# A change to a kernel

A Trainium2 kernel in raw Bass. Each change is traced through the code before it is run; then its result is given, and at the end why.

## The inputs

From the reference program:

~~~python
kernel_name = 'mk_conv_attn_hybrid_d2_conv_nchw96_f8f633'
~~~

The reference program's inputs, by name, type and shape:

~~~text
x: float32 [8, 96, 64, 64]
L0_conv_ln1_g: float32 [96]
L0_conv_ln1_b: float32 [96]
L0_conv_skip_scale: float32 [96]
L0_conv_ln2_g: float32 [96]
L0_conv_ln2_b: float32 [96]
L0_conv_skip_scale2: float32 [96]
L0_conv_in_proj_w: float32 [384, 96]
L0_conv_conv2d_w: float32 [192, 1, 3, 3]
L0_conv_conv2d_b: float32 [192]
L0_conv_x_proj_w: float32 [4, 38, 192]
L0_conv_dt_projs_w: float32 [4, 192, 6]
L0_conv_dt_projs_b: float32 [4, 192]
L0_conv_A_logs: float32 [768, 16]
L0_conv_Ds: float32 [768]
L0_conv_out_norm_g: float32 [192]
L0_conv_out_norm_b: float32 [192]
L0_conv_out_proj_w: float32 [96, 192]
L0_conv_cab_w1: float32 [32, 96, 3, 3]
L0_conv_cab_b1: float32 [32]
L0_conv_cab_w2: float32 [96, 32, 3, 3]
L0_conv_cab_b2: float32 [96]
L0_conv_ca_w1: float32 [3, 96, 1, 1]
L0_conv_ca_b1: float32 [3]
L0_conv_ca_w2: float32 [96, 3, 1, 1]
L0_conv_ca_b2: float32 [96]
L1_attn_Wqkv: float32 [96, 288]
L1_attn_bqkv: float32 [288]
L1_attn_Wff: float32 [96, 96]
L1_attn_bff: float32 [96]
L1_ffn_W1: float32 [384, 96]
L1_ffn_b1: float32 [384]
L1_ffn_W2: float32 [96, 384]
L1_ffn_b2: float32 [96]
~~~

## The kernel

This version passes the check below. Parts that the changes do not touch are left out, as marked.

~~~python
import concourse.bass as bass
import numpy as np
from concourse import mybir
from contextlib import ExitStack
F32 = mybir.dt.float32
BF16 = mybir.dt.bfloat16
F16 = mybir.dt.float16
F8 = mybir.dt.float8e5
ALU = mybir.AluOpType
ACT = mybir.ActivationFunctionType
AX_X = mybir.AxisListType.X
NB, C, H, W = 8, 96, 64, 64
L = H * W
DI = 2 * C
DA = 128
DR = DI - DA
NS = 16
RANK = 6
XR3 = 3 * (RANK + 2 * NS)
NDIR = 4
# ... lines 21 to 23 left out
GROUPS = 32
# ... lines 25 to 30 left out
CH = 512
NCH = L // CH
RPC = CH // W
# ... lines 34 to 42 stand in the diff
CRING = 4
BRING = 2
SUMS_AT = ((11,), (12,), (13,), (14,), (15,), (), (0,), (1,), (2,), (3,), (4,), (5,), (6, 7), (8,), (9,), (10,))
OWN_FROM = 6
B_AHEAD = 4
POOLED = (2, 5, 7, 10, 13, 15)
# ... lines 49 to 55 left out
    at, cols = 0, {}
# ... lines 57 to 68 left out
    at, cols = 0, {}
# ... lines 70 to 74 left out
    at, cols = 0, {}
# ... lines 76 to 79 left out
def build(nc, x, weights, phase_weights, setup_weights, out, gate_dram, gn_dram):
# ... lines 81 to 83 left out
    x3_col, post_col = pcols["w_x3"][0], pcols["cab1"][0]
    scols, n_scols = setup_columns()
    place = [(nc.sbuf_base + 31) // 32 * 32]
    def put(name, shape, dt):
        size = int(np.prod(shape[1:])) * (4 if dt == F32 else 2 if dt in (BF16, F16) else 1)
        t = nc.alloc_sbuf_tensor_at(name, shape, dt, offset=place[0])
        place[0] += (size + 31) // 32 * 32
        return t
    wt = put("wt", [128, n_cols], F32)
    conv_w = put("conv_w", [128, 9], F32)
# ... lines 94 to 100 left out
    b1_q8 = put("b1_q8", [128, MT], F8)
    b2_q8 = put("b2_q8", [C, 1], F8)
# ... lines 103 to 109 stand in the diff
    KB16 = L * 4
    B0 = 6 * KB16
    PADB = (PAD * PAD * 4 + 31) // 32 * 32
    B1, B2, C0 = B0 + PADB, B0 + 2 * PADB, B0 + 3 * PADB
    def big(name, slot, parts=128):
        return at(name, [parts, L], F32, slot)
    def col(name, p=128, i=None):
        first, shape = cols[name]
        ap = wt[0:p, first:first + int(np.prod(shape))]
        if len(shape) == 2:
            ap = ap.rearrange("p (a b) -> p a b", a=shape[0])
        if len(shape) == 3:
            ap = ap.rearrange("p (a b c) -> p a b c", a=shape[0], b=shape[1])
        return ap if i is None else ap[:, i:i + 1]
    def phase_col(t, name, p=128):
        first, shape = pcols[name]
        first -= post_col if first >= post_col else x3_col if first >= x3_col else 0
        ap = t[0:p, first:first + int(np.prod(shape))]
        if len(shape) == 2:
            ap = ap.rearrange("p (a b) -> p a b", a=shape[0])
        if len(shape) == 3:
            ap = ap.rearrange("p (a b c) -> p a b c", a=shape[0], b=shape[1])
        return ap
    def scol(t, name, p=128):
        first, shape = scols[name]
        ap = t[0:p, first:first + int(np.prod(shape))]
# ... lines 136 to 157 stand in the diff
                    for n, where in (("hi", (B1, 4 * KB16)), ("mid", (B1 + HALF, 4 * KB16 + HALF)),
                                     ("low", (C0 + 512 + 4096, 5 * KB16))))
    ya = big("ya", 4 * KB16)
    yr = big("yr", 5 * KB16)
    KB4 = SC * 4
    scan_place = iter(range(B0, B0 + 64 * KB4, KB4))
    def scan_buf(name, ring=None):
        first = [next(scan_place) for _ in range(ring or 1)][0]
# ... lines 166 to 196 left out
    x3 = big("x3", 2 * KB16, C)
    KB1 = CH * 2
    h16 = at("h16", [128, 2, MT, CH], F16, B0)
    h16b = at("h16b", [128, 2, MT, CH], F16, B0 + 6 * KB1)
    h8 = at("h8", [128, 2, MT, CH], F8, B0 + 12 * KB1)
    y16 = at("y16", [C, 2, CH], F16, B0 + 15 * KB1)
    y16b = at("y16b", [C, 2, CH], F16, B0 + 17 * KB1)
    q1 = at("q1", [C, 2, CH], F8, B0 + 19 * KB1)
# ... lines 205 to 218 stand in the diff
        c_in_0 c_in_1 c_in_2 c_in_3 b_in_0 b_in_1
        back_in yr_mm yr_copied on_mean_mm on_centered on_squared on_var_mm on_log on_rsqrt on_unit on_affine
# ... lines 221 to 227 left out
        S = {n: ctx.enter_context(nc.semaphore(n)) for n in names}
# ... lines 229 to 231 left out
        def load_x(sp, b, nat_in, tok_in):
            sp.dma_start(x_nat[:, :], xv[bass.ds(b, 1)].rearrange("a c l -> (a c) l")).then_inc(nat_in, 16)
            with sp.Fori(0, GROUPS) as g:
                sp.dma_start(x_tok[:, bass.ds(g, 1), :].rearrange("p a c -> p (a c)"),
                             xt[bass.ds(b * GROUPS + g, 1)].rearrange("a p c -> (a p) c")).then_inc(tok_in, 16)
        with nc.Block() as block:
            @block.sync
            def _(sp):
# ... lines 240 to 254 stand in the diff
                                          scol(setup, "sel", XR3)[:, half, :].unsqueeze(2).broadcast_to([XR3, NS, 128]))
                src = scol(setup, "dt_w", XR3)
                nc.vector.tensor_copy(dt_w[:, 0, :, :], src).then_inc(S["setup_dve"], 1)
                dve.wait_ge(S["setup_dve"], 1)
                nc.vector.tensor_tensor(dt_r[:, :, :], src, dt_w[:, 0, :, :], ALU.subtract).then_inc(S["setup_dve"], 1)
# ... lines 260 to 263 left out
                nc.vector.tensor_reduce(d_sum[:, :], scol(setup, "ds"), AX_X, ALU.add).then_inc(S["setup_d"], 1)
                dve.wait_ge(S["setup_d"], 1)
                for i in range(2):
                    nc.vector.tensor_scalar(d_diag[:, i, :], col("ident"), d_sum[:, i:i + 1], None, ALU.mult)
# ... lines 268 to 272 left out
                nc.vector.tensor_copy(b1_q[:, :], b1_q8[:, :])
                nc.vector.tensor_copy(b2_q[:, :], b2_q8[:, :])
# ... lines 275 to 290 stand in the diff
        def ln_exp_tables(act):
            act.add_instruction(mybir.InstLoadActFuncSet(name=nc.get_next_instruction_name(),
                                                         act_func_set_id=LN_EXP_SET, ins=[], outs=[]))
        def sl(j):
            return slice(j * CH, (j + 1) * CH) if isinstance(j, int) else bass.ds(j * CH, CH)
        def rows(j, by=0):
            return slice(j * RPC + by, j * RPC + by + RPC) if isinstance(j, int) else bass.ds(j * RPC + by, RPC)
        def rc(ap):
            return ap.rearrange("p (r w) -> p r w", w=W)
# ... lines 300 to 304 left out
        def wait_free(eng, freed, j, slots=1):
            if j >= slots:
                eng.wait_ge(freed, j - slots + 1)
        def ln_sum(pe, j, src, ready, bank, freed, done):
            pe.wait_ge(ready, j + 1)
            wait_free(pe, freed, j)
            pe.matmul(bank[0:C, :], col("ones_c", C), src[0:C, sl(j)], start=True, stop=True).then_inc(done, 1)
        def ln_center(dve, j, src, bank, mean_mm, cen, centered):
            dve.wait_ge(mean_mm, j + 1)
            dve.tensor_tensor(cen[:, sl(j)], src[0:C, sl(j)], bank[0:C, :], ALU.subtract).then_inc(centered, 1)
# ... lines 315 to 317 left out
        def ln_root(act, j, bank, var_mm, root, logged, done, p=C):
            act.wait_ge(var_mm, j + 1)
            act.activation(root[:, sl(j)], bank[0:p, :], ACT.Ln, bias=col("eps", p)).then_inc(logged, 1)
            act.wait_ge(logged, j + 1)
            act.activation(root[:, sl(j)], root[:, sl(j)], ACT.Exp, scale=-0.5).then_inc(done, 1)
        def ln_unit(dve, j, cen, root, rooted, unit, done):
# ... lines 324 to 348 stand in the diff
                       .then_inc(S["gn_act"], 1)
                    def affine(j):
                        act.wait_ge(S["ln1_unit"], j + 1)
                        act.activation(cen1[:, sl(j)], cen1[:, sl(j)], ACT.Identity, bias=col("ln1", C, 1),
                                       scale=col("ln1", C, 0)).then_inc(S["ln1_ready"], 1)
# ... lines 354 to 361 stand in the diff
                              (3, affine), (4, z_out))
                @block.vector
                def _(dve):
                    for j in range(NCH):
                        dve.bn_stats(rs1[:, 8 * j:8 * j + 6], x_nat[:, sl(j)]).then_inc(S["gn_stats"], 1)
                    dve.wait_ge(S["gn_stats"], NCH)
                    stats = rs1[:, 0:64].rearrange("p (j s) -> p j s", s=8)[:, :, 0:6]
                    dve.bn_aggr(rs1[:, 64:66], stats).then_inc(S["gn_dve"], 1)
                    dve.wait_ge(S["mean_mm"], 1)
                    dve.tensor_tensor(rs1[:, 66:67], rs1[:, 64:65], bank["xi"][0:C, 0:1], ALU.subtract)\
                       .then_inc(S["gn_dve"], 1)
                    dve.wait_ge(S["gn_dve"], 2)
                    dve.scalar_tensor_tensor(rs1[:, 67:68], rs1[:, 66:67], rs1[:, 66:67], rs1[:, 65:66],
                                             ALU.mult, ALU.add).then_inc(S["gn_dve"], 1)
                    dve.wait_ge(S["gn_dve"], 3)
# ... lines 377 to 383 stand in the diff
                        four = lambda ap: ap.rearrange("p (g t) -> p g t", g=4)
                        scale = gn_small[:, 4 * j:4 * j + 4].unsqueeze(2).broadcast_to([C, 4, 128])
                        shift = gn_small[:, 32 + 4 * j:36 + 4 * j].unsqueeze(2).broadcast_to([C, 4, 128])
                        dve.wait_ge(S["x_turned"], j + 1)
                        dve.tensor_tensor(four(gn_t[:, sl(j)]), four(bank[f"turn{j % 2}"][0:C, :]), scale, ALU.mult)\
                           .then_inc(S["gn_scaled"], 1)
                        dve.wait_ge(S["gn_scaled"], j + 1)
                        dve.tensor_tensor(four(gn_t[:, sl(j)]), four(gn_t[:, sl(j)]), shift, ALU.add)\
                           .then_inc(S["gn_ready"], 1)
                    def x_out(j):
# ... lines 394 to 402 stand in the diff
                              (3, lambda j: ln_unit(dve, j, cen1, rs1, S["ln1_rsqrt"], cen1, S["ln1_unit"])),
                              (4, x_out))
                @block.tensor
                def _(pe):
                    pe.wait_ge(S["gn_dve"], 1)
# ... lines 408 to 419 stand in the diff
                            mm = pe.transpose(bank[f"turn{j % 2}"][0:C, q * 128:(q + 1) * 128], x_tok[:, 4 * j + q, :],
                                              col("ident"))
# ... lines 422 to 431 stand in the diff
                              (2, lambda j: ln_sum(pe, j, sq1, S["ln1_squared"], bank["var"], S["ln1_log"],
                                                   S["ln1_var_mm"])),
# ... lines 434 to 440 left out
        def to_rows(eng, o, part, g, kind):
# ... lines 442 to 444 left out
            return eng.dma_start(bc_dram[2 * g + kind, 1, :, part * (L // 2):(part + 1) * (L // 2)],
                                 xf_col[part][row:row + NS, :])
        def prep_b():
            xp_bank = [ps[2 + i // SLOTS][i % SLOTS] for i in range(2 * SLOTS)]
            with nc.Block() as block:
                @block.sync
# ... lines 451 to 458 stand in the diff
                        to_parts_dt(sp, 0, 0, g, hi).then_inc(S["parts_in"], 16)
                    sp.wait_ge(S["xp_out"], NCH)
# ... lines 461 to 463 left out
                    sp.wait_ge(S["xp_mid"], NCH)
# ... lines 465 to 467 left out
                    sp.wait_ge(S["xp_low"], NCH)
                    for g in range(2):
                        to_parts(sp, 0, 2, g, low).then_inc(S["parts_in"], 16)
                        to_parts_dt(sp, 0, 2, g, low).then_inc(S["parts_in"], 16)
                    sp.wait_ge(S["xp_out"], NCH + NCH // 2)
# ... lines 473 to 500 stand in the diff
                            pe.wait_ge(S["xp_out"], i - 2 * SLOTS + 1)
                        out_ = xp_bank[i % (2 * SLOTS)]
                        if o == 0:
                            pe.matmul(out_, w_xp[:, 0, :], ua[:, sl(j)], start=True, stop=False)
# ... lines 505 to 535 stand in the diff
                        act.copy(xf, xp_bank[i % (2 * SLOTS)][0:XROWS, :]).then_inc(S["xp_out"], 1)
                    def middle(i):
                        o, j = divmod(i, NCH)
                        act.wait_ge(S["xp_rest"], i + 1)
                        act.copy(mid[o][:, sl(j)], rest[:, i % SLOTS, :]).then_inc(S["xp_mid"], 1)
                    for i in range(2 * NCH + 1):
                        if i < 2 * NCH:
                            take(i)
                        if i > 0:
# ... lines 545 to 561 stand in the diff
                        dve.wait_ge(S["xp_out"], i + 1)
                        if i >= SLOTS:
                            dve.wait_ge(S["xp_low"], i - SLOTS + 1)
                        dve.tensor_tensor(rest[:, i % SLOTS, :], xp_bank[i % (2 * SLOTS)][0:PIECE, :],
                                          hi[o][:, sl(j)], ALU.subtract).then_inc(S["xp_rest"], 1)
                    def lowest(i):
                        o, j = divmod(i, NCH)
                        dve.wait_ge(S["xp_mid"], i + 1)
                        dve.tensor_tensor(low[o][:, sl(j)], rest[:, i % SLOTS, :], mid[o][:, sl(j)], ALU.subtract)\
                           .then_inc(S["xp_low"], 1)
# ... lines 572 to 576 left out
        def scan():
# ... lines 578 to 602 left out
            with nc.Block() as block:
                @block.sync
                def _(sp):
                    def spread_row(T, at, kind, n, dst, landed):
                        if T % 3 < 2:
                            sp.dma_start(dst, bc_dram[2 * (T // 3) + kind, T % 3, n:n + 1, span(at * SC, SC)]
                                         .broadcast_to([128, SC])).then_inc(S[landed], 16)
                        else:
                            for h in range(2):
                                sp.dma_start(dst[DR * h:DR * h + DR, :],
                                             bc_dram[2 * (T // 3) + kind, h, n:n + 1, span(at * SC, SC)]
                                             .broadcast_to([DR, SC])).then_inc(S[landed], 16)
# ... lines 615 to 630 left out
                    def late(i):
                        if i < 4:
                            to_rows(sp, 1, 1, i // 2, i % 2).then_inc(S["bc_stored"], 16)
                        else:
                            p = (i - 4) // 4
                            which = to_parts if i % 2 == 0 else to_parts_dt
                            which(sp, 1, p, i // 2 % 2, (hi, mid, low)[p]).then_inc(S["parts_in"], 16)
# ... lines 638 to 644 left out
                def _(pe):
                    pe.sem_inc(S["summed"], CREDIT)
                    def spread(T, at, bank, n):
                        first = (0, 128, 64)[T % 3]
                        own = slice(0, 3 * NS) if T == 0 else slice(0, XR3)
                        for q in range(2):
                            mm = pe.matmul(bank[:, q * CH:(q + 1) * CH], sel[own, n, first:first + 128],
                                           part_cols(at, 2 * (T // 3), q, own), start=True, stop=True)
                        return mm
                    def pre_dt(T, at):
# ... lines 655 to 657 left out
                        for q in range(2):
                            for i, (k, w) in enumerate(ways):
                                for p in range(3):
                                    mm = pe.matmul(pc[:, q * CH:(q + 1) * CH], dt_w[own, p, w, :],
                                                   part_cols(at, k, q, own), start=(i == 0 and p == 0),
                                                   stop=(i == len(ways) - 1 and p == 2))
                        mm.then_inc(S["pre_mm"], 1)
                    def add_up(g, n):
# ... lines 666 to 668 left out
                        for q in range(2):
                            mm = pe.matmul(py[:, q * CH:(q + 1) * CH], col("ident"),
                                           state[:, slot(g, n), q * CH:(q + 1) * CH],
                                           start=(n == 0), stop=False)
                        mm.then_inc(S["summed"], 1)
                        if n == NS - 1:
                            add_y(g // NSC, chunk_at(g // NSC, g % NSC)).then_inc(S["y_summed"], 1)
                    def add_y(T, at):
                        old = (ua, None, ur, ya, None, yr)[T]
                        for q in range(2):
                            o = py[:, q * CH:(q + 1) * CH]
                            if T % 3 == 1:
                                by_col = ya[:, :].rearrange("p (h w) -> p w h", w=W)[:, rows(2 * at + q), :]
                                mm = pe.matmul(rc(o), col("ident"), by_col, start=False, stop=True)
                            else:
                                mm = pe.matmul(o, d_diag[:, T // 2, :] if T in (0, 2) else col("ident"),
# ... lines 685 to 710 left out
                def _(act):
                    ln_exp_tables(act)
                    for q in ("carried", "y_taken"):
                        act.sem_inc(S[q], CREDIT)
                    def take_y(T, at, g):
# ... lines 716 to 719 left out
                        act.copy(chunk(yr if T % 3 == 2 else ya, T, at), like(py[:, :], T)).then_inc(S["y_taken"], 1)
                    def carry_on(T, g, n):
                        last = SC - 1 if T < 3 else 0
                        act.wait_ge(S["scanned"], g * NS + n + 1 + CREDIT)
                        act.copy(carry[:, n:n + 1], state[:, slot(g, n), last:last + 1]).then_inc(S["carried"], 1)
                    def softplus_abs(T, g):
                        bias = col("dt_b", 128, T)
                        act.wait_ge(S["pre_mm"], g + 1)
                        act.activation(zexp[:, :], pc[:, :], ACT.Abs, bias=bias).then_inc(S["dt_abs"], 1)
# ... lines 729 to 843 left out
                def _(pool):
                    pool.sem_inc(S["weighted"], CREDIT)
                    pool.sem_inc(S["dbu_pooled"], CREDIT)
                    def times_b(T, c, i):
# ... lines 848 to 850 left out
                        last = POOLED[i - BRING] if i >= BRING else POOLED[i - BRING] - NS
# ... lines 852 to 864 left out
        def post_a(img):
            bank = dict(zip(("yr", "on_mean", "on_var", "out", "ln2_mean", "ln2_var", "cab1_0", "cab1_1"),
                            sum(ps, [])))
            with nc.Block() as block:
# ... lines 869 to 877 left out
                def _(pe):
                    first = cols["ident"][0] + DR
                    hi_ = wt[:, first:first + 128]
                    def fold(j):
                        turned = yr[:, :].rearrange("p (w h) -> p h w", h=H)[:, rows(j), :]
# ... lines 883 to 909 left out
                    def cab1(j):
                        pe.wait_ge(S["ln2_ready"], min(j + 2, NCH))
                        wait_free(pe, S["sides_out"], j, 2)
                        for t in range(3):
                            mm = pe.matmul(bank[f"cab1_{j % 2}"][0:C, :], phase_col(post_w, "cab1", C)[:, t, :],
# ... lines 915 to 922 left out
                    def cab2(j):
                        pe.wait_ge(S["gelu_out"], min(j + 2, NCH))
                        wait_free(pe, S["cb_out"], j, 2)
                        for t in range(3):
                            mm = pe.matmul(ps[0][j % 2][0:C, :], phase_col(post_w, "cab2", C)[:, t, :],
# ... lines 928 to 937 left out
                def _(act):
# ... lines 939 to 952 left out
                    def ln2_affine(j):
                        act.wait_ge(S["ln2_unit"], j + 1)
                        act.activation(cpad[:, rows(j, 1), :], rc(cen2[:, sl(j)]), ACT.Identity,
                                       bias=col("ln2", C, 1), scale=col("ln2", C, 0)).then_inc(S["ln2_ready"], 1)
# ... lines 957 to 965 left out
                    def gelu(j):
                        act.wait_ge(S["side_mm"], j + 1)
                        for i in range(3):
                            dst, src = (slice(1, W), slice(0, W - 1)) if i == 0 else \
                                (slice(0, W), slice(0, W)) if i == 1 else (slice(0, W - 1), slice(1, W))
                            last = act.activation(hs[32 * i:32 * i + 32, rows(j, 1), dst],
# ... lines 972 to 974 left out
                    def cab2_out(j):
                        act.wait_ge(S["cab2_mm"], j + 1)
                        act.activation(cb[:, sl(j)], ps[0][j % 2][0:C, :], ACT.Identity,
                                       bias=col("cab2_b", C)).then_inc(S["cb_out"], 1)
# ... lines 979 to 983 left out
                    act.activation(small[0:C, 18:19], ps[1][1][0:C, 0:1], ACT.Sigmoid,
                                   bias=col("ca2_b", C)).then_inc(S["ca_ready"], 1)
# ... lines 986 to 992 left out
                def _(dve):
# ... lines 994 to 1026 left out
                    def sides(j):
                        dve.wait_ge(S["cab1_mm"], j + 1)
                        for i in range(3):
                            dst, src = (slice(1, W), slice(0, W - 1)) if i == 0 else \
                                (slice(0, W), slice(0, W)) if i == 1 else (slice(0, W - 1), slice(1, W))
                            last = dve.tensor_copy(rc(side[32 * i:32 * i + 32, sl(j)])[:, :, dst],
# ... lines 1033 to 1042 left out
        def post_b(img, b):
            bank = dict(zip(("t1_mean", "t1_var", "kv0", "kv1", "kvt", "m", "f"), sum(ps, [])))
            bank.update(zip(("attn", "t2_mean", "t2_var", "y", "h0", "h1", "h2"), sum(ps, [])))
            with nc.Block() as block:
# ... lines 1047 to 1057 left out
                def _(pe):
                    def kv_proj(j):
                        pe.wait_ge(S["tn_ready"], j + 1)
                        for i in (2 * j, 2 * j + 1):
                            wait_free(pe, S["kv_copied"], i, 2)
                            for q in range(2):
                                t = 2 * i + q
                                mm = pe.matmul(bank[f"kv{i % 2}"][:, q * 2 * C:(q + 1) * 2 * C],
# ... lines 1066 to 1218 left out
    def put(name, value, p0=0):
        t, (first, shape) = (wt, cols[name]) if name in cols else (wp, pcols[name]) if name in pcols else \
            (ws, scols[name])
        value = _np.asarray(value)
        t[p0:p0 + value.shape[0], first:first + int(_np.prod(shape))] = value.reshape(value.shape[0], -1)
# ... lines 1224 to 1235 left out
    ds = g["Ds"].reshape(NDIR, DI)
# ... lines 1237 to 1296 left out
    part = _np.where(row < 6 * NS, row // NS % 3, (row - 6 * NS) // RANK)
# ... lines 1298 to 1302 left out
    half_of = _np.where(row < 6 * NS, row // (3 * NS), -1)
# ... lines 1304 to 1316 left out
    gates = nc.dram_tensor("gates", (DI, L), F32, kind="Internal").ap()
# ... lines 1318 to 1321 left out
~~~

## The check

Each version is built for the chip and then run in the instruction-level simulator with its race detector on. The run must end, and the outputs must be finite and agree with the reference within bounds. A version can fail by a data race, a semaphore race, a deadlock, NaN or inf, wrong values, a read of memory that it has not written, or a refusal by the build. The simulator fills memory that was never written with NaN and refuses most reads of bytes that still belong to an earlier tile.

## Change 1, to the kernel above

~~~diff
--- before.py
+++ after.py
@@ -34,9 +34,9 @@
 SC = 1024
 NSC = L // SC
 PAD = W + 2
-CRR = 16
-CRC = CRR * W
-CONVR = H // CRR
+PE_TAPS = 5
+HH = H // 2
+POOL_ROWS = HH // 2
 SLOTS = 2
 CREDIT = 4
 RING = 7
@@ -103,7 +103,7 @@
     b1_q = put("b1_q", [128, MT], F32)
     b2_q = put("b2_q", [C, 1], F32)
     carry = put("carry", [128, NS], F32)
-    w_xp = put("w_xp", [128, 4, 128], F32)
+    w_xp = put("w_xp", [128, 5, 128], F32)
     base = place[0]
     def at(name, shape, dt, offset):
         return nc.alloc_sbuf_tensor_at(name, shape, dt, offset=base + offset)
@@ -136,22 +136,26 @@
         return ap.rearrange("p (a b) -> p a b", a=shape[0]) if len(shape) == 2 else ap
     x_tok = at("x_tok", [128, GROUPS, C], F32, B2 + 1536)
     x_nat = big("x_nat", C0 + 512, C)
-    w_in_sb = at("w_in_sb", [128, x3_col], F32, KB16)
+    w_in_sb = at("w_in_sb", [128, 128 + 3 * DR + 128], F32, KB16)
     gn_t = big("gn_t", 2 * KB16, C)
     cen1 = big("cen1", 3 * KB16, C)
     sq1 = big("sq1", 0, C)
     rs1 = big("rs1", 5 * KB16, C)
-    pad = [at(f"pad{i}", [128, PAD, PAD], F32, o) for i, o in enumerate((B0, B1))]
+    pad_a = at("pad_a", [128, PAD, PAD], F32, B0)
+    pad_r = at("pad_r", [128, HH + 2, PAD], F32, B1)
     gate_a = big("gate_a", B2)
-    gate_r = big("gate_r", 4 * KB16, DR)
+    gate_r = at("gate_r", [128, L // 2], F32, 4 * KB16)
     gn_small = at("gn_small", [C, 64], F32, C0)
-    conv_diag = at("conv_diag", [128, 9, 128], F32, C0 + 512 + 20480)
+    conv_diag = at("conv_diag", [128, PE_TAPS, 128], F32, C0 + 512 + 20480)
     rest = at("rest", [PIECE, SLOTS, CH], F32, C0 + 512)
     ua = big("ua", 0)
     ur = big("ur", KB16)
     parts = at("parts", [XR3, NDIR, L], BF16, 2 * KB16)
-    conv_acc = big("conv_acc", 5 * KB16)
     HALF = KB16 // 2
+    conv_acc = at("conv_acc", [128, SC], F32, 5 * KB16)
+    conv_tap = at("conv_tap", [128, 2, SC], F32, 5 * KB16 + SC * 4)
+    ur_rows = at("ur_rows", [128, L // 2], F32, 2 * KB16 + HALF)
+    ur_cols = at("ur_cols", [128, W, HH], F32, 3 * KB16 + HALF)
     xf_nat = big("xf_nat", B0, XROWS)
     xf_col = [at(f"xf_col{i}", [XROWS, L // 2], F32, o) for i, o in enumerate((C0 + 512 + 12288, 5 * KB16 + HALF))]
     hi, mid, low = ([at(f"{n}{i}", [PIECE, L], BF16, o) for i, o in enumerate(where)]
@@ -205,14 +209,15 @@
     setup = at("setup", [128, n_scols], F32, 0)
     dt_r = at("dt_r", [XR3, 8, 128], F32, KB16)
     w_x3_sb = at("w_x3_sb", [128, post_col - x3_col], F32, 2 * KB16)
+    w_x3_up = at("w_x3_up", [128, post_col - x3_col], F32, 3 * KB16)
     with ExitStack() as ctx:
         ps2 = [ctx.enter_context(nc.psum_tensor(f"ps{i}", [128, SC], F32)) for i in range(4)]
         ps = [[t[:, s * CH:(s + 1) * CH] for s in range(SLOTS)] for t in ps2]
         names = """w_loaded w_in_loaded post_w_loaded setup_act setup_dve setup_pool setup_d
         x_nat_in x_tok_in gn_stats gn_dve mean_mm gn_mm gn_act scales_ready x_turned gn_scaled gn_ready
         ln1_mean_mm ln1_centered ln1_squared ln1_var_mm ln1_log ln1_rsqrt ln1_unit ln1_ready pads_zero
-        xi_mm xi_out xr_mm xr_out za_mm za_out zr_mm zr_out gn_stored gates_ready gates_stored
-        conv_mm u_ready conv_r ur_ready xp_mm xp_hi xp_out xp_rest xp_mid xp_low
+        xi_mm xi_out mix_mm xr_out za_mm za_out zr_out halo_mm gn_stored gates_ready gates_stored
+        conv_mm conv_taps u_ready conv_r conv_p conv_sum ur_ready ur_in xp_mm xp_hi xp_out xp_rest xp_mid xp_low
         parts_zero bc_stored parts_in
         pre_mm dt_abs dt_relu dt_exp dt_one dt_ln dt_low dt_high delta_sum delta_ready du_ready
         b_mm decayed dbu_ready dbu_pooled scanned carried weighted summed y_summed y_taken
@@ -240,15 +245,16 @@
                 sp.dma_start(wt[:, :], weights).then_inc(S["w_loaded"], 16)
                 sp.dma_start(setup[:, :], setup_weights).then_inc(S["w_loaded"], 16)
                 sp.dma_start(w_x3_sb[:, :], phase_weights[:, x3_col:post_col]).then_inc(S["w_loaded"], 16)
+                sp.dma_start(w_x3_up[DR:128, :], phase_weights[0:DR, x3_col:post_col]).then_inc(S["w_loaded"], 16)
                 load_x(sp, 0, S["w_loaded"], S["w_loaded"])
-                sp.wait_ge(S["w_loaded"], 64 + 16 * GROUPS)
+                sp.wait_ge(S["w_loaded"], 80 + 16 * GROUPS)
             @block.scalar
             def _(act):
-                act.wait_ge(S["w_loaded"], 64 + 16 * GROUPS)
+                act.wait_ge(S["w_loaded"], 80 + 16 * GROUPS)
                 nc.scalar.activation(a_neg[:, :, :], scol(setup, "a_log"), ACT.Exp).then_inc(S["setup_act"], 1)
             @block.vector
             def _(dve):
-                dve.wait_ge(S["w_loaded"], 64 + 16 * GROUPS)
+                dve.wait_ge(S["w_loaded"], 80 + 16 * GROUPS)
                 nc.vector.tensor_copy(conv_w[:, :], scol(setup, "conv_w"))
                 for half in range(2):
                     nc.vector.tensor_copy(sel[:, :, half * 128:half * 128 + 128],
@@ -275,16 +281,16 @@
                 dve.wait_ge(S["setup_act"], 1)
                 nc.vector.tensor_scalar(a_neg[:, :, :], a_neg[:, :, :], -1.0, None, ALU.mult)
                 dve.wait_ge(S["setup_pool"], 1)
-                w3 = phase_col(w_x3_sb, "w_x3")
+                w3, w3_up = phase_col(w_x3_sb, "w_x3"), phase_col(w_x3_up, "w_x3")
                 for g in range(2):
                     for order in range(2):
-                        for i, src, lo_p, hi_p in ((order, order, 0, 128),
-                                                   (2 + order, 2, DR * order, DR * order + DR)):
+                        places = ((w3, order, order, 0, 128), (w3, 2 + order, 2, DR * order, DR * order + DR))
+                        for from_, i, src, lo_p, hi_p in places + (((w3_up, 4, 2, DR, 128),) if order == 0 else ()):
                             for to, st, first, count in ((NS * g, 2 * g, 3 * NS * order, NS),
                                                          (C_ROW + NS * g, 2 * g + 1, 3 * NS * order, NS),
                                                          (DT0 + RANK * g, 2 * g + order, 6 * NS, RANK)):
                                 nc.vector.tensor_copy(w_xp[lo_p:hi_p, i, to:to + count],
-                                                      w3[lo_p:hi_p, st, src, first:first + count])
+                                                      from_[lo_p:hi_p, st, src, first:first + count])
             @block.gpsimd
             def _(pool):
                 pool.memset(w_xp[:, :, :], 0.0).then_inc(S["setup_pool"], 1)
@@ -324,25 +330,28 @@
             dve.wait_ge(rooted, j + 1)
             dve.tensor_tensor(unit[0:C, sl(j)], cen[:, sl(j)], root[:, sl(j)], ALU.mult).then_inc(done, 1)
         def prep_a(img):
-            bank = dict(zip(("turn0", "turn1", "mean", "za", "var", "zr", "xi", "xr"), sum(ps, [])))
+            bank = dict(zip(("turn0", "turn1", "mean", "za", "var", "halo", "xi", "mix"), sum(ps, [])))
             with nc.Block() as block:
                 @block.sync
                 def _(sp):
-                    sp.dma_start(w_in_sb[:, :], phase_weights[:, 0:x3_col]).then_inc(S["w_in_loaded"], 16)
+                    for to, from_, count in ((0, 0, 128 + DR), (128 + DR, 384, DR), (128 + 2 * DR, 128, DR),
+                                             (128 + 3 * DR, 256, 128)):
+                        sp.dma_start(w_in_sb[:, to:to + count], phase_weights[:, from_:from_ + count])\
+                          .then_inc(S["w_in_loaded"], 16)
                     sp.wait_ge(S["gn_ready"], NCH)
                     sp.dma_start(gn_dram, gn_t[:, :]).then_inc(S["gn_stored"], 16)
                 @block.gpsimd
                 def _(pool):
-                    for i in range(2):
-                        pool.memset(pad[i][:, :, :], 0.0).then_inc(S["pads_zero"], 1)
-                    for t in range(9):
+                    pool.memset(pad_a[:, :, :], 0.0).then_inc(S["pads_zero"], 1)
+                    pool.memset(pad_r[:, :, :], 0.0).then_inc(S["pads_zero"], 1)
+                    for t in range(PE_TAPS):
                         pool.tensor_tensor(conv_diag[:, t, :], col("ident"), conv_w[:, t:t + 1].broadcast_to([128, 128]),
                                            ALU.mult)
                 @block.scalar
                 def _(act):
                     ln_exp_tables(act)
                     act.wait_ge(S["gn_mm"], 1)
-                    act.activation(gn_small[:, 0:32], bank["xr"][0:C, 32:64], ACT.Ln,
+                    act.activation(gn_small[:, 0:32], bank["mix"][0:C, 32:64], ACT.Ln,
                                    bias=col("eps", C)).then_inc(S["gn_act"], 1)
                     act.wait_ge(S["gn_act"], 1)
                     act.activation(gn_small[:, 0:32], gn_small[:, 0:32], ACT.Exp, scale=-0.5)\
@@ -354,8 +363,9 @@
                     def z_out(j):
                         act.wait_ge(S["za_mm"], j + 1)
                         act.copy(gate_a[:, sl(j)], bank["za"]).then_inc(S["za_out"], 1)
-                        act.wait_ge(S["zr_mm"], j + 1)
-                        act.copy(gate_r[:, sl(j)], bank["zr"][0:DR, :]).then_inc(S["zr_out"], 1)
+                        act.wait_ge(S["mix_mm"], j + 1)
+                        p = slice(DR, 128) if j < NCH // 2 else slice(0, DR)
+                        act.copy(gate_r[p, sl(j % (NCH // 2))], bank["mix"][p, :]).then_inc(S["zr_out"], 1)
                     staggered((1, lambda j: ln_square(act, j, cen1, S["ln1_centered"], sq1, S["ln1_squared"])),
                               (2, lambda j: ln_root(act, j, bank["var"], S["ln1_var_mm"], rs1, S["ln1_log"],
                                                     S["ln1_rsqrt"])),
@@ -377,7 +387,7 @@
                     dve.tensor_copy(rs1[:, 128:224], rs1[:, 64:65].broadcast_to([C, C])).then_inc(S["gn_dve"], 1)
                     dve.tensor_copy(rs1[:, 256:352], rs1[:, 67:68].broadcast_to([C, C])).then_inc(S["gn_dve"], 1)
                     dve.wait_ge(S["gn_act"], 2)
-                    dve.scalar_tensor_tensor(gn_small[:, 32:64], bank["xr"][0:C, 0:32], -1.0, gn_small[:, 0:32],
+                    dve.scalar_tensor_tensor(gn_small[:, 32:64], bank["mix"][0:C, 0:32], -1.0, gn_small[:, 0:32],
                                              ALU.mult, ALU.mult).then_inc(S["scales_ready"], 1)
                     dve.wait_ge(S["scales_ready"], 1)
                     def normalise(j):
@@ -394,9 +404,15 @@
                         if j == 0:
                             dve.wait_ge(S["pads_zero"], 2)
                         dve.wait_ge(S["xi_mm"], j + 1)
-                        dve.tensor_copy(pad[0][:, rows(j, 1), 1:W + 1], rc(bank["xi"])).then_inc(S["xi_out"], 1)
-                        dve.wait_ge(S["xr_mm"], j + 1)
-                        dve.tensor_copy(pad[1][:, rows(j, 1), 1:W + 1], rc(bank["xr"])).then_inc(S["xr_out"], 1)
+                        dve.tensor_copy(pad_a[:, rows(j, 1), 1:W + 1], rc(bank["xi"])).then_inc(S["xi_out"], 1)
+                        dve.wait_ge(S["mix_mm"], j + 1)
+                        p = slice(0, DR) if j < NCH // 2 else slice(DR, 128)
+                        dve.tensor_copy(pad_r[p, rows(j % (NCH // 2), 1), 1:W + 1], rc(bank["mix"][p, :]))\
+                           .then_inc(S["xr_out"], 1)
+                        if j == NCH // 2:
+                            dve.wait_ge(S["halo_mm"], 1)
+                            dve.tensor_copy(pad_r[DR:128, 0, 1:W + 1], bank["halo"][DR:128, 0:W])
+                            dve.tensor_copy(pad_r[0:DR, HH + 1, 1:W + 1], bank["halo"][0:DR, W:2 * W])
                     staggered((0, normalise),
                               (1, lambda j: ln_center(dve, j, gn_t, bank["mean"], S["ln1_mean_mm"], cen1,
                                                       S["ln1_centered"])),
@@ -408,12 +424,12 @@
                     pe.matmul(bank["xi"][0:C, 0:1], col("block3", C), rs1[:, 64:65], start=True, stop=True)\
                       .then_inc(S["mean_mm"], 1)
                     pe.wait_ge(S["gn_dve"], 5)
-                    pe.matmul(bank["xr"][0:C, 0:32], rs1[:, 128:224], col("groups", C), start=True, stop=True)
-                    pe.matmul(bank["xr"][0:C, 32:64], rs1[:, 256:352], col("groups", C), start=True, stop=True)\
+                    pe.matmul(bank["mix"][0:C, 0:32], rs1[:, 128:224], col("groups", C), start=True, stop=True)
+                    pe.matmul(bank["mix"][0:C, 32:64], rs1[:, 256:352], col("groups", C), start=True, stop=True)\
                       .then_inc(S["gn_mm"], 1)
                     pe.wait_ge(S["scales_ready"], 1)
-                    pe.wait_ge(S["w_in_loaded"], 16)
-                    w_in = phase_col(w_in_sb, "w_in", C)
+                    pe.wait_ge(S["w_in_loaded"], 64)
+                    w_in = w_in_sb[0:C, :]
                     def turn(j):
                         wait_free(pe, S["gn_scaled"], j, 2)
                         for q in range(4):
@@ -422,10 +438,21 @@
                         mm.then_inc(S["x_turned"], 1)
                     def in_proj(j):
                         pe.wait_ge(S["ln1_ready"], j + 1)
-                        for name, lo, hi_ in (("xi", 0, 128), ("xr", 128, 256), ("za", 256, 384), ("zr", 384, 512)):
-                            wait_free(pe, S[name + "_out"], j)
-                            pe.matmul(bank[name], w_in[:, lo:hi_], cen1[:, sl(j)], start=True, stop=True)\
-                              .then_inc(S[name + "_mm"], 1)
+                        low, up = w_in[:, 128:256], w_in[:, 128 + DR:256 + DR]
+                        wait_free(pe, S["xi_out"], j)
+                        pe.matmul(bank["xi"], w_in[:, 0:128], cen1[:, sl(j)], start=True, stop=True)\
+                          .then_inc(S["xi_mm"], 1)
+                        wait_free(pe, S["xr_out"], j)
+                        wait_free(pe, S["zr_out"], j)
+                        pe.matmul(bank["mix"], low if j < NCH // 2 else up, cen1[:, sl(j)], start=True, stop=True)\
+                          .then_inc(S["mix_mm"], 1)
+                        if j == NCH // 2:
+                            pe.matmul(bank["halo"][:, 0:W], up, cen1[:, j * CH - W:j * CH], start=True, stop=True)
+                            pe.matmul(bank["halo"][:, W:2 * W], low, cen1[:, j * CH:j * CH + W], start=True, stop=True)\
+                              .then_inc(S["halo_mm"], 1)
+                        wait_free(pe, S["za_out"], j)
+                        pe.matmul(bank["za"], w_in[:, 256 + DR:384 + DR], cen1[:, sl(j)], start=True, stop=True)\
+                          .then_inc(S["za_mm"], 1)
                     staggered((0, turn),
                               (1, lambda j: ln_sum(pe, j, gn_t, S["gn_ready"], bank["mean"], S["ln1_centered"],
                                                    S["ln1_mean_mm"])),
@@ -451,8 +478,14 @@
                 def _(sp):
                     sp.wait_ge(S["gates_ready"], NCH)
                     sp.dma_start(gate_dram[0:DA, :], gate_a[:, :]).then_inc(S["gates_stored"], 16)
-                    sp.dma_start(gate_dram[DA:DI, :], gate_r[:, :]).then_inc(S["gates_stored"], 16)
-                    sp.wait_ge(S["parts_zero"], 2)
+                    sp.dma_start(gate_dram[DA:DI, 0:L // 2], gate_r[DR:128, :]).then_inc(S["gates_stored"], 16)
+                    sp.dma_start(gate_dram[DA:DI, L // 2:L], gate_r[0:DR, :]).then_inc(S["gates_stored"], 16)
+                    sp.wait_ge(S["ur_ready"], 2)
+                    half_of = ur[DR:128, :].rearrange("p (w h) -> p w h", h=H)
+                    sp.dma_start(half_of[:, :, 0:HH], ur_cols[0:DR, :, :]).then_inc(S["ur_in"], 16)
+                    sp.dma_start(half_of[:, :, HH:H], ur_cols[DR:128, :, :]).then_inc(S["ur_in"], 16)
+                    sp.dma_start(ur[0:DR, 0:L // 2], ur_rows[0:DR, :]).then_inc(S["ur_in"], 16)
+                    sp.dma_start(ur[0:DR, L // 2:L], ur_rows[DR:128, :]).then_inc(S["ur_in"], 16)
                     sp.wait_ge(S["xp_hi"], NCH)
                     for g in range(2):
                         to_parts(sp, 0, 0, g, hi).then_inc(S["parts_in"], 16)
@@ -473,28 +506,41 @@
                     for g in range(2):
                         for kind in range(2):
                             to_rows(sp, 1, 0, g, kind).then_inc(S["bc_stored"], 16)
-                    sp.wait_ge(S["gates_stored"], 32)
+                    sp.wait_ge(S["gates_stored"], 48)
                     sp.wait_ge(S["bc_stored"], 8 * 16)
                     sp.wait_ge(S["parts_in"], 12 * 16)
                 @block.gpsimd
                 def _(pool):
-                    pool.wait_ge(S["gn_stored"], 16)
+                    def tap_times(t):
+                        tap = pad_r[:, t // 3:t // 3 + POOL_ROWS, t % 3:t % 3 + W]
+                        pool.tensor_scalar(rc(conv_tap[:, t % 2, :] if t else conv_acc[:, :]), tap,
+                                           col("conv_wr")[:, t:t + 1], None, ALU.mult).then_inc(S["conv_p"], 1)
+                    tap_times(0)
+                    tap_times(1)
+                    for t in range(1, 9):
+                        if t < 8:
+                            if t > 1:
+                                pool.wait_ge(S["conv_sum"], t - 1)
+                            tap_times(t + 1)
+                        pool.wait_ge(S["conv_p"], t + 1)
+                        pool.tensor_tensor(conv_acc[:, :], conv_acc[:, :], conv_tap[:, t % 2, :], ALU.add)\
+                            .then_inc(S["conv_sum"], 1)
+                    pool.wait_ge(S["ur_in"], 64)
+                    pool.wait_ge(S["xp_mm"], NCH)
                     for k in (1, 3):
                         pool.memset(parts[0:6 * NS, k, :], 0.0).then_inc(S["parts_zero"], 1)
                 @block.tensor
                 def _(pe):
-                    with pe.Fori(0, NCH // SLOTS) as pair_of:
+                    for i in range(NCH // SLOTS):
+                        wait_free(pe, S["u_ready"], i, 2)
                         for s in range(SLOTS):
-                            j = pair_of * SLOTS + s
-                            pe.wait_ge(S["u_ready"], j + 1)
-                            for t in range(9):
-                                mm = pe.matmul(ps[0][s], conv_diag[:, t, :],
-                                               pad[0][:, rows(j, t // 3), t % 3:t % 3 + W],
-                                               start=(t == 0), stop=(t == 8))
-                            mm.then_inc(S["conv_mm"], 1)
-                    pe.wait_ge(S["u_ready"], NCH + SLOTS)
-                    pe.wait_ge(S["ur_ready"], CONVR)
-                    for i in range(2 * NCH):
+                            j = i * SLOTS + s
+                            for t in range(PE_TAPS):
+                                mm = pe.matmul(ps[i % 2][s], conv_diag[:, t, :],
+                                               pad_a[:, rows(j, t // 3), t % 3:t % 3 + W],
+                                               start=(t == 0), stop=(t == PE_TAPS - 1))
+                        mm.then_inc(S["conv_mm"], 1)
+                    def project_a(i):
                         o, j = divmod(i, NCH)
                         if i >= 2 * SLOTS:
                             pe.wait_ge(S["xp_rest"], i - 2 * SLOTS + 1)
@@ -505,31 +551,56 @@
                         else:
                             by_col = ua[:, :].rearrange("p (h w) -> p w h", w=W)[:, rows(j), :]
                             pe.matmul(rc(out_), w_xp[:, 1, :], by_col, start=True, stop=False)
-                        pe.matmul(out_, w_xp[:, 2 + o, :], ur[:, sl(j)], start=False, stop=True)\
+                    def project_r(i):
+                        o, j = divmod(i, NCH)
+                        if i == NCH:
+                            pe.wait_ge(S["ur_in"], 64)
+                        if o == 0:
+                            weight, src = w_xp[:, 2 if j < NCH // 2 else 4, :], ur_rows[:, sl(j % (NCH // 2))]
+                        else:
+                            weight, src = w_xp[:, 3, :], ur[:, sl(j)]
+                        pe.matmul(xp_bank[i % (2 * SLOTS)], weight, src, start=False, stop=True)\
                           .then_inc(S["xp_mm"], 1)
+                    pe.wait_ge(S["u_ready"], NCH // SLOTS)
+                    pe.wait_ge(S["ur_ready"], 1)
+                    for i in range(2 * SLOTS):
+                        project_a(i)
+                    pe.wait_ge(S["ur_ready"], 2)
+                    for i in range(2 * SLOTS):
+                        project_r(i)
+                    for i in range(2 * SLOTS, 2 * NCH):
+                        project_a(i)
+                        project_r(i)
                 @block.scalar
                 def _(act):
-                    act.sem_inc(S["u_ready"], SLOTS)
-                    with act.Fori(0, NCH // SLOTS) as pair_of:
-                        for s in range(SLOTS):
-                            j = pair_of * SLOTS + s
-                            act.wait_ge(S["conv_mm"], j + 1)
-                            act.activation(ua[:, sl(j)], ps[0][s], ACT.Silu, bias=col("conv_b", 128, 0))\
-                               .then_inc(S["u_ready"], 1)
-                            act.activation(gate_a[:, sl(j)], gate_a[:, sl(j)], ACT.Silu)
-                            act.activation(gate_r[:, sl(j)], gate_r[:, sl(j)], ACT.Silu)\
-                               .then_inc(S["gates_ready"], 1)
-                        act.wait_ge(S["conv_r"], 9 * pair_of + 9)
-                        part = bass.ds(pair_of * CRC, CRC)
-                        act.activation(ur[0:DR, part], conv_acc[0:DR, part], ACT.Silu,
-                                       bias=col("conv_b", 128, 1)[0:DR, :])
-                        turned = ur[DR:128, :].rearrange("p (w h) -> p h w", h=H)[:, bass.ds(pair_of * CRR, CRR), :]
-                        act.activation(turned, rc(conv_acc[DR:128, part]), ACT.Silu,
-                                       bias=col("conv_b", 128, 1)[DR:128, :]).then_inc(S["ur_ready"], 1)
+                    def u_out(i):
+                        act.wait_ge(S["conv_taps"], (9 - PE_TAPS) * (i + 1))
+                        act.activation(ua[:, i * SC:(i + 1) * SC], ps2[i % 2][:, :], ACT.Silu,
+                                       bias=col("conv_b", 128, 0)).then_inc(S["u_ready"], 1)
+                    def gates(j):
+                        last = act.activation(gate_a[:, sl(j)], gate_a[:, sl(j)], ACT.Silu)
+                        if j < NCH // 2:
+                            last = act.activation(gate_r[:, sl(j)], gate_r[:, sl(j)], ACT.Silu)
+                        last.then_inc(S["gates_ready"], 1)
+                    def ur_out(src, first, count):
+                        bias = col("conv_b", 128, 1)
+                        act.activation(ur_rows[:, first * W:(first + count) * W], src, ACT.Silu, bias=bias)
+                        turned = ur_cols[:, :, :].rearrange("p w h -> p h w")[:, first:first + count, :]
+                        return act.activation(turned, rc(src), ACT.Silu, bias=bias)
+                    for j in range(NCH // 2):
+                        gates(j)
+                    act.wait_ge(S["gn_stored"], 16)
+                    act.wait_ge(S["conv_r"], 9)
+                    ur_out(ps2[2][:, :], POOL_ROWS, HH - POOL_ROWS).then_inc(S["ur_ready"], 1)
+                    for i in range(NCH // SLOTS):
+                        u_out(i)
+                        gates(NCH // 2 + i)
+                    act.wait_ge(S["conv_sum"], 8)
+                    ur_out(conv_acc[:, :], 0, POOL_ROWS).then_inc(S["ur_ready"], 1)
                     def take(i):
                         o, j = divmod(i, NCH)
                         if i == NCH:
-                            act.wait_ge(S["gates_stored"], 32)
+                            act.wait_ge(S["gates_stored"], 48)
                         act.wait_ge(S["xp_mm"], i + 1)
                         act.copy(hi[o][:, sl(j)], xp_bank[i % (2 * SLOTS)][0:PIECE, :]).then_inc(S["xp_hi"], 1)
                         xf = xf_nat[:, sl(j)] if o == 0 else xf_col[j // 4][:, sl(j % 4)]
@@ -545,17 +616,26 @@
                             middle(i - 1)
                 @block.vector
                 def _(dve):
-                    with dve.Fori(0, CONVR) as j:
-                        acc = rc(conv_acc[:, bass.ds(j * CRC, CRC)])
-                        for t in range(9):
-                            tap = pad[1][:, bass.ds(j * CRR + t // 3, CRR), t % 3:t % 3 + W]
-                            weight = col("conv_wr")[:, t:t + 1]
-                            if t == 0:
-                                dve.tensor_scalar(acc, tap, weight, None, ALU.mult).then_inc(S["conv_r"], 1)
+                    acc = rc(ps2[2][:, :])
+                    for t in range(9):
+                        tap = pad_r[:, POOL_ROWS + t // 3:HH + t // 3, t % 3:t % 3 + W]
+                        weight = col("conv_wr")[:, t:t + 1]
+                        if t == 0:
+                            dve.tensor_scalar(acc, tap, weight, None, ALU.mult).then_inc(S["conv_r"], 1)
+                        else:
+                            dve.wait_ge(S["conv_r"], t)
+                            dve.scalar_tensor_tensor(acc, tap, weight, acc, ALU.mult, ALU.add)\
+                               .then_inc(S["conv_r"], 1)
+                    for i in range(NCH // SLOTS):
+                        acc = rc(ps2[i % 2][:, :])
+                        for k, t in enumerate(range(PE_TAPS, 9)):
+                            tap = pad_a[:, i * SLOTS * RPC + t // 3:i * SLOTS * RPC + t // 3 + SLOTS * RPC, t % 3:t % 3 + W]
+                            if k == 0:
+                                dve.wait_ge(S["conv_mm"], i + 1)
                             else:
-                                dve.wait_ge(S["conv_r"], 9 * j + t)
-                                dve.scalar_tensor_tensor(acc, tap, weight, acc, ALU.mult, ALU.add)\
-                                   .then_inc(S["conv_r"], 1)
+                                dve.wait_ge(S["conv_taps"], (9 - PE_TAPS) * i + k)
+                            dve.scalar_tensor_tensor(acc, tap, conv_w[:, t:t + 1], acc, ALU.mult, ALU.add)\
+                               .then_inc(S["conv_taps"], 1)
                     def remainder(i):
                         o, j = divmod(i, NCH)
                         dve.wait_ge(S["xp_hi"], i + 1)
~~~

### Trace

1. The hunks, in diff order.
- Constants: PE_TAPS=5, HH=32, POOL_ROWS=16 replace CRR/CRC/CONVR. `w_xp` grows to 5 slots (+512 B).
- Layout: `w_in_sb` has 448 columns. `pad_a` is at B0, `pad_r` [128,34,66] at B1, `gate_r` [128,2048], `conv_diag` 5 taps, `conv_acc`/`conv_tap` at 5*KB16. `ur_rows` and `ur_cols` lie in the upper halves of slots 2 and 3.
- Semaphores: `mix_mm`, `halo_mm`, `conv_taps`, `conv_p`, `conv_sum`, `ur_in` are new.
- Setup: `w_x3_up` load, count 64 to 80, `w_xp` slot 4.
- prep_a: banks `mix` and `halo`, four weight DMAs, split gate and pad copies.
- prep_b: convolution split over PE, DVE and Pool; ur gathered by DMA; `project_a`/`project_r`; new waits.

2. Setup counts. `wt`, `setup`, `w_x3_sb`, `w_x3_up` and x_nat give 5*16=80, plus 16*GROUPS for tokens. The waits match. Slot 4 of `w_xp` takes `w3_up[64:128]`, which the new DMA fills from phase rows 0:64. The memset zeroes the rest, so no unwritten partition is read.

3. Are the weight columns right? DMAs give [0:192]=xi,xr; [192:256]=zr from 384; [256:320]=xr; [320:448]=za. `low`=128:256 is xr then zr, `up`=192:320 is zr then xr, and za is 320:448. Four increments reach `wait_ge(S["w_in_loaded"], 64)`.

4. The `mix` bank. At j=0, DVE copies partitions 0:64 and ACT copies 64:128; at j=4 and j=7 they swap. They may run together in one bank, but in different quadrants, which the Trainium skill's PSUM page states is clean. PE refills only after `xr_out` and `zr_out` reach j. ACT writes `gate_r[64:128]` for j<4 and `gate_r[0:64]` after; the stores into `gate_dram[DA:DI]` use the same halves.

5. Halo. At j=4, `cen1[:, 1984:2048]` (row 31) with `up` lands on 64:128, and `cen1[:, 2048:2112]` (row 32) with `low` on 0:64. The copies go to pad rows 0 and 33. The second `start=True` clears bits, not data. Both copies follow `halo_mm` and the pad memsets; the block end separates them from prep_b.

6. Overlaps in prep_b. `ur_rows` occupies 2*KB16+8192 to 3*KB16, over gn_t's upper half; ACT has `act.wait_ge(S["gn_stored"], 16)` before writing it. These ranges are exactly parts k=1 and k=3. Pool memsets them after `ur_in` 64 and `xp_mm` 8, hence after the DMA reads and the order-0 matmuls. The bodies of to_parts are left out; the visible memset covers only k=1,3.

7. Removed `parts_zero` wait on SP: does the gn_t read still precede the parts DMAs? SP waits `xp_hi` 8, incremented by ACT after its `gn_stored` wait. Ordered, for the k=0,2 halves.

8. PE and DVE on conv a. i=0 writes ps2[0], i=1 ps2[1]; i=2 waits `u_ready` 1, i=3 waits 2. DVE waits `conv_mm` i+1, then `conv_taps` 4i+1, 4i+2, 4i+3. ACT waits 4(i+1), with 16 at the end. Each DVE step has one SBUF input and one PSUM input, fp32 output: legal. Tap rows reach 48+2+16=66, inside pad_a.

9. DVE on conv r. Rows 16+t//3 to 32+t//3, maximum 34; each step waits `conv_r` t, and ACT waits 9. `project_a(0)` writes ps[2][0] only after `ur_ready` 1, so ACT has left ps2[2].

10. Pool on conv r, by hand. Before the loop: tap 0 into conv_acc (`conv_p` 1), tap 1 into slot 1 (2).
- t=1: tap 2 into slot 0 (3); wait conv_p 2; add slot 1 (`conv_sum` 1). conv_p 2 covers the first writes of conv_acc and slot 1.
- t=2: wait conv_sum 1; tap 3 into slot 1; wait conv_p 3; add. The read of conv_acc is covered by conv_sum 1.
- t=5: wait conv_sum 4; tap 6 into slot 0; wait conv_p 6; add, covered.
- t=7: wait conv_sum 6; tap 8 into slot 0 (conv_p 9); wait conv_p 8; add slot 1, which will make conv_sum 7.
- t=8: `if t < 8` is false, and the line `pool.wait_ge(S["conv_sum"], t - 1)` stands inside it. Only `wait_ge(S["conv_p"], 9)` remains.

11. Does conv_p 9 imply that the t=7 add is complete? It is incremented by `tap_times(8)`, issued before that add, so it says nothing about it. The t=8 add therefore reads and rewrites `conv_acc` right after the t=7 add wrote it, with no wait on conv_sum 7. Slot 0 itself is covered.

12. Does Pool order close it? The GPSIMD page says consecutive Pool instructions are not a barrier between cores and proves stale bytes only across different cores; here each core rereads its own 16 partitions. It gives no statement that a same-core read-after-write through SBUF is ordered. The kernel's own Pool waits on `conv_p` and `conv_sum`, and DVE's and ACT's waits between dependent steps, treat same-engine dependencies as needing a semaphore. The pair stays unordered for the race detector.

13. Remaining places. The ACT read of conv_acc waits conv_sum 8. `hi[0]` over pad_r follows conv_sum 8 and conv_r 9; `xf_nat` over pad_a follows conv_taps 16; `hi[1]` over gate_r follows `gates_stored` 48, three DMAs. `gates_ready` totals 4+4=8. `ur_in` is four DMAs, 64, waited before the first read of `ur`. The ur_cols halves map to h 0:32 and 32:64. Chain Pool → ACT `ur_ready` 2 → SP `ur_in`, which both PE at i=8 and the Pool memset wait for, has no cycle. `project_r` uses slot 2 for j<4 and slot 4 for j≥4, matching the halves.

14. Weighing. The arithmetic, banks and DMA counts close. One place does not: the last Pool accumulation lacks the conv_sum 7 wait on every schedule. The forecast is a reported data race on `conv_acc` between the t=7 and t=8 adds; the doubt left is whether the detector orders consecutive Pool instructions on the same partitions.

Verdict before the run: it fails with a data race (chance of passing: 17 in 100).

### Result

The version failed with a data race.

~~~text
RaceCondition: Single-core race (core 0)
READ(conv_acc_81) without proper synchronization with prior op WRITE(conv_acc_81) which is Pool instruction #30, but this READ is only synchronized with Pool instructions through #29.
Prior Instruction I-749 :  PL TensorTensor wait:S[conv_p]>=8 out=[dt.float32@conv_acc_81_set:[[1024, 128], [1, 1024]]] in=[dt.float32@conv_acc_81_set:[[1024, 128], [1, 1024]], dt.float32@conv_tap_82_set+1024:[[2048, 128], [1, 1024]]] op=AluOpType.add  update:S[conv_sum]++1
Current Instruction I-751 :  PL TensorTensor wait:S[conv_p]>=9 out=[dt.float32@conv_acc_81_set:[[1024, 128], [1, 1024]]] in=[dt.float32@conv_acc_81_set:[[1024, 128], [1, 1024]], dt.float32@conv_tap_82_set:[[2048, 128], [1, 1024]]] op=AluOpType.add  update:S[conv_sum]++1
  F
~~~

## Trying a fix

Steps 10 and 11 found this: Pool #30 is the t=7 add, I-749 with `conv_p` >= 8. The reader I-751 is the t=8 add, whose `conv_p` >= 9 covers Pool only through #29, `tap_times(8)`. A `conv_sum` 7 wait is missing, because the `conv_sum` wait sits under `if t < 8`.

~~~diff
--- before.py
+++ after.py
@@ -519,7 +519,7 @@
                     tap_times(1)
                     for t in range(1, 9):
+                        if t > 1:
+                            pool.wait_ge(S["conv_sum"], t - 1)
                         if t < 8:
-                            if t > 1:
-                                pool.wait_ge(S["conv_sum"], t - 1)
                             tap_times(t + 1)
                         pool.wait_ge(S["conv_p"], t + 1)
~~~

At t=8 Pool now waits for `conv_sum` 7, the increment of the t=7 add, before it reads and rewrites `conv_acc`. For t=1 to 7 the order of waits and writes is unchanged. Seven adds precede the new wait, so it cannot deadlock, and no total changes. The remaining risk is a fault that this race hid, chiefly the dropped `parts_zero` wait with the left-out body of `to_parts`; the printed overlaps and counts otherwise close. Chance of passing: 84 in 100.

The patched version passed the check.

The run confirms that with `conv_sum` 7 waited at t = 8 the check passes, so the dropped `parts_zero` wait that the forecast feared raised no fault in it; the patched version was not run on a chip. The patch cures the order and keeps the split of the convolution over PE, DVE and Pool. It gives up only the issue of the last add before the t = 7 add is complete. No other printed place shows the same slip.

## Why change 1 failed

The deciding rule comes from the message: a Pool read needs proper synchronization with the prior Pool write, here a wait that covers it. Before the change DVE alone accumulated `conv_acc`, and each step after the first waited for `conv_r` `9 * j + t`, the step before it.

Harm on a chip is unclear. Both adds cover the same 128 partitions, so each Q7 core rereads what it wrote itself, and the Trainium skill's GPSIMD page documents stale reads for partitions that a different core wrote.

The trace in hindsight. The forecast was right. Steps 10 and 11 decided it, and both hold: the hand run to t = 8 found the one remaining wait and saw what it leaves uncovered. The doubt in steps 12 and 14, whether the detector orders consecutive Pool instructions on the same partitions, is settled: it does not. Step 6 left the bodies of `to_parts` open because they are not printed; the patched version passed with them as they are.

To carry over. When an in-place accumulation is split into multiply and add on one engine, run the last trip by hand. If the wait on the previous add sits under a condition meant for the prefetch, the final add loses it, and a semaphore counting the multiplies covers no add that is issued after the last multiply it waits for.
